# Cross-attention with output projection, residual addition and layer normalisation

A Trainium2 kernel in Tile, and a series of changes to it. Each change is traced through the code, then its result is given.

The kernel handles 64 tiles of 128 query rows, 16 tiles to a batch: the loop over `u` traces tiles 0 to 53 in pairs, and the words of `ORDER` trace the rest through `do`. TensorE runs the projections from high and low float32r halves and the scores against `kct`; VectorE adds the mask and finds each row's extreme, ScalarE takes exponentials with their sums, and GpSimd normalises. VectorE transposes the probabilities in 32 x 32 blocks into "B" tiles, DMAs regroup them into "PT" tiles with the keys on partitions, and `av` multiplies them by `vsb`. The output projection, residual, layernorm and store follow a few tiles behind. Tracked dependencies between reads and writes order the engines and DMAs, and slot counts per tag (two for "PT", eight for "o" and for the PSUM banks) bound how far they run ahead.

## The reference

~~~python
import numpy as np
import jax
import jax.numpy as jnp
def _softmax(x, axis=-1):
    return jax.nn.softmax(x, axis=axis)
def _gelu(x):
    return jax.nn.gelu(x, approximate=True)
def _silu(x):
    return jax.nn.silu(x)
def _sigmoid(x):
    return jax.nn.sigmoid(x)
def _layernorm(x, axis=-1, eps=1e-05):
    m = jnp.mean(x, axis=axis, keepdims=True)
    v = jnp.var(x, axis=axis, keepdims=True)
    return (x - m) / jnp.sqrt(v + eps)
def _scatter_add(tgt, idx, src, axis=0):
    return tgt.at[idx].add(src)
def _segment_sum(src, seg, n):
    return jax.ops.segment_sum(src, seg, n)
kernel_name = 'mk_xattn_seq_d1_seqx_r2_da25b8'
def setup_inputs(seed: int=0):
    np.random.seed(seed)
    _w = jnp.asarray
    def _rec_inputs():
        import jax
        import jax.numpy as jnp
        _rk = jax.random.key(seed)
        x = -0.0002928 + 1 * jax.random.normal(jax.random.fold_in(_rk, 1), (4, 2048, 512), jnp.float32)
        _lenS = 2048 - jax.random.randint(jax.random.fold_in(_rk, 7), (4,), 0, max(1, 2048 // 4) + 1, jnp.int32)
        _lenS2 = 77 - jax.random.randint(jax.random.fold_in(_rk, 8), (4,), 0, max(1, 77 // 4) + 1, jnp.int32)
        _ctx_1024P = jax.random.normal(jax.random.fold_in(_rk, 11), (4, 16, 512), jnp.float32)
        _ctx_1024c = jax.random.dirichlet(jax.random.fold_in(_rk, 511), 0.3 * jnp.ones((16,), jnp.float32), (4, 77))
        _ctx_1024t = jnp.einsum('bsk,bkd->bsd', _ctx_1024c, _ctx_1024P)
        _ctx_1024t = _ctx_1024t * jax.lax.rsqrt(jnp.mean(jnp.square(_ctx_1024t)) + 1e-12) * 0.953939
        ctx_1024 = -1.39393e-06 + 0.999914 * (_ctx_1024t + 0.3 * jax.random.normal(jax.random.fold_in(_rk, 611), (4, 77, 512), jnp.float32))
        _validS = jnp.arange(2048)[None, :] < _lenS[:, None]
        _validS2 = jnp.arange(77)[None, :] < _lenS2[:, None]
        _causal = jnp.tril(jnp.ones((2048, 2048), dtype=bool))
        mask_BxSxS2_bk1 = jnp.broadcast_to(_validS2[:, None, :], (4, 2048, 77))
        return (x, ctx_1024, mask_BxSxS2_bk1)
    x, ctx_1024, mask_BxSxS2_bk1 = _rec_inputs()
    def _L0_xattn_setup():
        import jax, jax.numpy as jnp
        import numpy as np
        B, S, D, H = (2, 1024, 512, 16)
        HD = D // H
        EPS = 1e-05
        key = jax.random.key(seed)
        ks = jax.random.split(key, 9)
        q = jax.random.normal(ks[0], (B, S, D), dtype=jnp.float32)
        k = jax.random.normal(ks[1], (B, S, D), dtype=jnp.float32)
        v = jax.random.normal(ks[2], (B, S, D), dtype=jnp.float32)
        sc = 1.0 / np.sqrt(D)
        wq = jax.random.normal(ks[3], (D, D), dtype=jnp.float32) * sc
        wk = jax.random.normal(ks[4], (D, D), dtype=jnp.float32) * sc
        wv = jax.random.normal(ks[5], (D, D), dtype=jnp.float32) * sc
        wo = jax.random.normal(ks[6], (D, D), dtype=jnp.float32) * sc
        gamma = jnp.ones((D,), dtype=jnp.float32)
        beta = jnp.zeros((D,), dtype=jnp.float32)
        causal = ~jnp.tril(jnp.ones((S, S), dtype=bool))
        mask = jnp.broadcast_to(causal, (B, S, S))
        return {'q': q, 'k': k, 'v': v, 'wq': wq, 'wk': wk, 'wv': wv, 'wo': wo, 'gamma': gamma, 'beta': beta, 'mask': mask}
    _L0_xattn_all = _L0_xattn_setup()
    _L0_xattn_in = {k: v for k, v in _L0_xattn_all.items() if k in ('wq', 'wk', 'wv', 'wo', 'gamma', 'beta')}
    del _L0_xattn_all
    return {'x': x, 'ctx_1024': ctx_1024, 'mask_BxSxS2_bk1': mask_BxSxS2_bk1, 'L0_xattn_wq': _L0_xattn_in['wq'], 'L0_xattn_wk': _L0_xattn_in['wk'], 'L0_xattn_wv': _L0_xattn_in['wv'], 'L0_xattn_wo': _L0_xattn_in['wo'], 'L0_xattn_gamma': _L0_xattn_in['gamma'], 'L0_xattn_beta': _L0_xattn_in['beta']}
def reference(x, ctx_1024, mask_BxSxS2_bk1, L0_xattn_wq, L0_xattn_wk, L0_xattn_wv, L0_xattn_wo, L0_xattn_gamma, L0_xattn_beta):
    import jax
    import jax.numpy as jnp
    def _L0_xattn_ref(q, k, v, wq, wk, wv, wo, gamma, beta, mask):
        import jax, jax.numpy as jnp
        import numpy as np
        B, S, D, H = (2, 1024, 512, 16)
        HD = D // H
        EPS = 1e-05
        Bq, Lq, _ = q.shape
        Lk = k.shape[1]
        qs = (q @ wq).reshape(Bq, Lq, H, HD).transpose(0, 2, 1, 3)
        ks_ = (k @ wk).reshape(Bq, Lk, H, HD).transpose(0, 2, 1, 3)
        vs = (v @ wv).reshape(Bq, Lk, H, HD).transpose(0, 2, 1, 3)
        scores = jnp.einsum('bhqd,bhkd->bhqk', qs, ks_) / jnp.sqrt(jnp.float32(HD))
        scores = jnp.where(mask[:, None, :, :], -jnp.inf, scores)
        attn_w = jax.nn.softmax(scores, axis=-1)
        attn = jnp.einsum('bhqk,bhkd->bhqd', attn_w, vs)
        attn = attn.transpose(0, 2, 1, 3).reshape(Bq, Lq, H * HD)
        out = attn @ wo + q
        mu = jnp.mean(out, axis=-1, keepdims=True)
        var = jnp.mean((out - mu) ** 2, axis=-1, keepdims=True)
        return (out - mu) / jnp.sqrt(var + EPS) * gamma + beta
    x = _L0_xattn_ref(x, ctx_1024, ctx_1024, L0_xattn_wq, L0_xattn_wk, L0_xattn_wv, L0_xattn_wo, L0_xattn_gamma, L0_xattn_beta, mask_BxSxS2_bk1)
    return x
_drawn_inputs = setup_inputs
def setup_inputs(seed=0):
    import zlib
    import numpy as np
    out = dict(_drawn_inputs(seed))
    spreads = {'L0_xattn_gamma': (1.0, 0.2), 'L0_xattn_beta': (0.0, 0.1)}
    factors = {}
    for name, (base, spread) in spreads.items():
        noise = np.random.default_rng([zlib.crc32(name.encode()), seed]).standard_normal(out[name].shape)
        drawn = base * np.exp(spread * noise) if base else spread * noise
        out[name] = jnp.asarray(drawn.astype(out[name].dtype))
    for name, factor in factors.items():
        out[name] = (out[name] * factor).astype(out[name].dtype)
    return out
~~~

## The kernel

This version passes the check below.

~~~python
import contextlib
from contextlib import ExitStack
import concourse.bass as bass
import concourse.tile as tile
from concourse import mybir
from concourse._compat import with_exitstack
F32 = mybir.dt.float32
F32R = mybir.dt.float32r
BF16 = mybir.dt.bfloat16
U8 = mybir.dt.uint8
AF = mybir.ActivationFunctionType
ALU = mybir.AluOpType
AX = mybir.AxisListType
PSUM = bass.MemoryType.PSUM
P = 128
D = 512
H = 16
HD = 32
NK = 77
TAIL_K = 19
NK2 = NK + TAIL_K
NP = H // 2
PW = 160
GH = 4
NG = H // GH
HEADS = [GH * g + j for j in range(GH) for g in range(NG)]
NC_D = D // P
BLK = 256
GRP = 2 * BLK
MASKED = -3.0e38
EPS = 1.0e-5
WARM = 10
NPB = 3
KSCALE = 1.0 / HD**0.5
LATE = 48
CUT = 27
ORDER = """
S54 i31 O49 x50 T54.0 T54.3 e54.0 T54.2 T54.1 e54.3 q58 S55 +49 k47 j31 x51 Q59 t53 e54.1 T55.1 P26.4s e54.2 T55.2
P26.6s P26.9g s49 V25 P26.1s k46 T55.0 x52 u49 e55.2 P26.8s q59 T55.3 P26.5s P26.7g S56 a25.0 r54 P26.10s y49 e55.1
Q63 P26.11s T56.1 n54 T56.0 P26.3s a25.1 e55.0 b25.0 b25.1 f47 t54 e55.3 S57 O51 q63 e56.0 r55 T56.3 n55 w47 T56.2
e56.3 x53 T57.0 T57.1 S58 e57.0 f46 T57.3 O48 t55 e56.2 T57.2 P27.4s e57.1 P27.5g z49 P26.0s P27.10g +51 Q61 w46
e56.1 P26.2g T58.3 P27.6s P27.3g +48 P27.7g P27.8a r56 s48 n56 e57.3 Q62 T58.0 x54 P27.0s s51 e58.0 P27.2s u48 T58.2
w49 T58.1 e58.3 Q60 q61 y48 e57.2 x55 t56 P27.9s e58.2 P27.11s S59 q60 P27.1s r57 q62 V26 n57 e58.1 T59.3 T59.1 r58
X50 T59.0 a26.0 n58 T59.2 e59.0 t57 S60 e59.1 O50 b26.0 P28.3g P28.8s z48 P28.9g a26.1 P28.6s e59.2 T60.1 P28.0g w48
T60.3 P28.2g P28.4s T60.0 e59.3 P28.10s V27 b26.1 P28.11s s50 O52 r59 a27.1 y50 e60.1 T60.2 n59 t58 a27.0 e60.2 S61
b27.1 u50 t59 e60.3 X53 u51 T61.1 P29.10s O53 e60.0 P29.11g b27.0 P28.5s P29.2g T61.0 x56 P28.7a P29.9g +52 P28.1s
e61.1 T61.3 P29.6s x57 S62 s53 P29.7s e61.0 P29.5s O55 T61.2 P29.0s r60 y53 e61.2 P29.3s x58 x59 T62.2 n60 T62.0
P29.1s e61.3 T62.3 S63 T62.1 u53 P29.8a t60 V28 e62.3 P29.4g x60 x61 z50 X54 r61 w50 +55 e62.2 n61 T63.1 X56 T63.0
a28.1 O54 e62.0 s52 t61 u52 e63.1 b28.1 x62 x63 P30.8g P30.7s V29 a28.0 y52 P30.2g P30.10a P30.4s b28.0 P30.0g P30.6s
P30.5a y51 P30.3g O56 z53 P30.11g P30.1s e62.1 T63.2 P30.9g z52 a29.0 r62 a29.1 z51 X57 e63.0 T63.3 n62 w51 w52 s54
O57 e63.2 b29.1 h63.0 b29.0 m63.0 e63.3 t62 u54 V30 h63.1 U62.8s s56 m63.1 U62.9s s57 O59 a30.0 U62.0s u56 U62.4a t63
w53 a30.1 U62.5g U62.2s y54 U63.0a U63.11g U62.10s y56 U62.1g O58 U62.11s U63.1a s55 u57 U63.4s U62.6a U62.7s b30.1
U63.10g z54 U62.3s U63.8a U63.9g b30.0 X60 U63.6g U63.5a U63.7s y55 O61 w54 +59 u55 U63.2s +58 U63.3s z55 y57 w55 O60
s58 s59 u58 +61 u59 s61 W62 y58 W63 c62 s60 u61 X62 c63 d62 u60 d63 O62 y61 y60 z57 y59 X63 z56 z58 O63 z59 z60 s62
w60 z61 s63 u62 w61 w58 w59 y62 w57 u63 w56 y63 z62 z63 w62 w63
"""
@with_exitstack
def xattn_layernorm(
    ctx: ExitStack,
    tc: tile.TileContext,
    x: bass.AP,
    xT: bass.AP,
    xT0: bass.AP,
    ctxT: bass.AP,
    mask: bass.AP,
    wq: bass.AP,
    wk: bass.AP,
    wv: bass.AP,
    wo: bass.AP,
    gamma: bass.AP,
    beta: bass.AP,
    out: bass.AP,
):
    nc = tc.nc
    NB = mask.shape[0]
    TPB = mask.shape[2]
    NT = NB * TPB
    NBLK = NT // 2
    ctx.enter_context(tc.manual_schedule())
    const = ctx.enter_context(tc.tile_pool(name="const", bufs=1))
    sb = ctx.enter_context(tc.tile_pool(name="sb", bufs=2))
    ps = ctx.enter_context(tc.tile_pool(name="ps", bufs=8, space=PSUM))
    def bank(name):
        return ps.tile([P, 512], F32, tag="mm", name=name)
    const.tile([P, 96], F32, name="pad")
    wqh = const.tile([P, NC_D, D], F32R, name="wqh")
    wql = const.tile([P, NC_D, D], F32R, name="wql")
    woh = const.tile([P, NC_D, D], F32R, name="woh")
    wol = const.tile([P, NC_D, D], F32R, name="wol")
    kct = const.tile([P, NG, NB, NK2], F32, name="kct")
    vsb = const.tile([NK2, NB, D], F32, name="vsb")
    gam = const.tile([P, D], F32, name="gam")
    bet = const.tile([P, D], F32, name="bet")
    small = const.tile([P, 128], F32, name="small")
    ident = const.tile([P, D // 2], F32, name="ident")
    warm = ident.bitcast(BF16)
    ident = ident[:, :P]
    mhalf, mneg, gates = small[:, 0:2], small[:, 2:4], small[:, 4:5]
    pbuf = [const.tile([P, NP, PW], F32, name=f"pbuf{i}") for i in range(NPB)]
    vm = small[:NK2, 64:128].rearrange("p (a r) -> p a r", a=2)
    stage_a = sb.tile([P, 2, NC_D, D], F32, tag="PT", name="stage_a")
    stage_b = sb.tile([P, 2, NC_D, D], F32, tag="PT", name="stage_b")
    ctx_f = sb.tile([P, NC_D, NB, NK2], F32, tag="B", name="ctx_f")
    ctx_h = sb.tile([P, NC_D, NB, NK2], F32R, tag="B", name="ctx_h")
    wvh = [sb.tile([P, D], F32R, tag="o", bufs=8, name=f"wvh{c}") for c in range(NC_D)]
    wv2 = [sb.tile([P, 2, D], F32R, tag=t, name=f"wvl{t}") for t in ("AH", "AL")]
    wvl = [wv2[c // 2][:, c % 2] for c in range(NC_D)]
    ctx_2 = [sb.tile([P, 2, NB, NK2], F32R, tag=t, name=f"ctx_l{t}") for t in ("AH", "AL")]
    ctx_s = [[ctx_h[:, c], ctx_2[c // 2][:, c % 2]] for c in range(NC_D)]
    def wview(w, c):
        return w[c * P : (c + 1) * P, :]
    def split(hi, lo, src):
        nc.scalar.copy(hi, src)
        nc.vector.tensor_tensor(lo, src, hi.bitcast(F32), ALU.subtract)
    def keys_of(h):
        return slice(TAIL_K, NK2) if h % 2 == 0 else slice(0, NK)
    fx, gx, qd, qp, bat, pts = {}, {}, {}, {}, {}, {}
    scs, nmax, sums, bts, at, pas = {}, {}, {}, {}, {}, {}
    od, pos, mvs, rns, vd, ris, ends = {}, {}, {}, {}, {}, {}, []
    def load_xT(g, c):
        fx[g, c] = sb.tile([P, 2, GRP], F32, tag="xtf", name=f"xtf_{g}_{c}")
        nc.sync.dma_start(fx[g, c], xT[g, :, c : c + 2])
    def cast_xT(g, c):
        if g not in gx:
            gx[g] = [sb.tile([P, NC_D, GRP], F32R, tag=t, name=f"{t}_{g}") for t in ("xth", "xtl")]
        nc.scalar.copy(gx[g][0][:, c : c + 2], fx[g, c])
    def split_xT(g, c):
        h, l = (a[:, c : c + 2] for a in gx[g])
        nc.gpsimd.tensor_tensor(l, fx.pop((g, c)), h.bitcast(F32), ALU.subtract)
    def q_rows(pq, m, g, rs):
        h, l = gx[g]
        n = 0
        for c in range(NC_D):
            for w, r in ((wqh, h), (wqh, l), (wql, h)):
                nc.tensor.matmul(pq, w[:, c, m * P : (m + 1) * P], r[:, c, rs], start=(n == 0), stop=(n == 11))
                n += 1
    def q_visit(g, m):
        if g not in qd:
            qd[g] = sb.tile([P, NG, GRP], F32, tag="q", name=f"q_{g}")
        pq = qp[g, m] = bank(f"pq_{g}_{m}")
        if g:
            q_rows(pq, m, g, slice(0, GRP))
        else:
            for i in range(2):
                q_rows(pq[:, i * BLK : (i + 1) * BLK], m + i, 0, slice(BLK, GRP))
    def q_evac(g, m):
        pq = qp.pop((g, m))
        if g:
            nc.vector.tensor_copy(qd[g][:, m, :], pq)
        else:
            nc.vector.tensor_copy(qd[0][:, m : m + 2, BLK:], pq.rearrange("p (m r) -> p m r", m=2))
    def keys_part(pks, m, cs):
        for c in cs:
            n = 0
            for w, i in ((woh, 0), (woh, 1), (wol, 0)):
                nc.tensor.matmul(
                    pks[m][:, : NB * (NK + 1)],
                    w[:, c, m * P : (m + 1) * P],
                    ctx_s[c][i][:, :, : NK + 1],
                    start=(c == 0 and n == 0),
                    stop=(c == NC_D - 1 and n == 2),
                )
                n += 1
    def keys_evac(pks, m):
        for i, eng in ((m, nc.scalar), (m + 1, nc.vector)):
            pk = pks[i][:, : NB * (NK + 1)].rearrange("p (b k) -> p b k", b=NB)[:, :, :NK]
            for dst, src in ((kct[:, i, :, TAIL_K:], pk), (kct[:, i, :, :TAIL_K], pk[:, :, NK - TAIL_K :])):
                if eng is nc.scalar:
                    eng.activation(dst, src, AF.Copy, scale=KSCALE)
                else:
                    eng.tensor_scalar(dst, src, KSCALE, None, ALU.mult)
    def value_rows():
        vi = sb.tile([NK2, 2, 32], F32, tag="o", bufs=8, name="vi")
        for q0 in range(0, NK2, 32):
            for a, (z0, z1) in enumerate(((NK, NK2), (NK - TAIL_K, NK))):
                nc.vector.memset(vi[q0 : q0 + 32, a], 1.0)
                lo, hi = max(z0, q0), min(z1, q0 + 32)
                if lo < hi:
                    nc.vector.memset(vi[q0 : q0 + 32, a, lo - q0 : hi - q0], 0.0)
        nc.vector.transpose(vm, vi)
    def values(b):
        pv = bank(f"pv_{b}")
        n = 0
        for c in range(NC_D):
            for i, v in ((0, wvh), (0, wvl), (1, wvh)):
                nc.tensor.matmul(pv[:NK2, :], ctx_s[c][i][:, b, :], v[c], start=(n == 0), stop=(n == 11))
                n += 1
        vd[b] = pv
    def values_evac(b):
        pv = vd.pop(b)[:NK2].rearrange("p (q a d) -> p q a d", a=2, d=HD)
        for a in range(2):
            nc.vector.tensor_scalar(
                vsb[:, b].rearrange("p (q a d) -> p q a d", a=2, d=HD)[:, :, a], pv[:, :, a], vm[:, a, 0:1], None, ALU.mult
            )
    def load_wv():
        for c in range(NC_D):
            nc.sync.dma_start(stage_b[:, 0, c], wview(wv, c))
            nc.gpsimd.dma_start(wvh[c], wview(wv, c))
    def gate(src):
        nc.gpsimd.tensor_copy(gates, src)
    def split_wv():
        for c in range(NC_D):
            nc.vector.tensor_tensor(wvl[c], stage_b[:, 0, c], wvh[c].bitcast(F32), ALU.subtract)
    def load_wo():
        for c in range(NC_D):
            nc.sync.dma_start(stage_b[:, 1, c], wview(wo, c))
        nc.gpsimd.dma_start(woh, wo.rearrange("(c p) e -> p c e", p=P))
        nc.sync.dma_start(gam, gamma.to_broadcast((P, D)))
        nc.sync.dma_start(bet, beta.to_broadcast((P, D)))
    def split_wo(c):
        nc.vector.tensor_tensor(wol[:, c], stage_b[:, 1, c], woh[:, c].bitcast(F32), ALU.subtract)
    def load_mask(b):
        m8 = sb.tile([P, TPB, NK], U8, tag="m8", bufs=1, name=f"m8_{b}")
        nc.sync.dma_start(m8, mask[b])
        mb = sb.tile([P, TPB, NK2], BF16, tag="mb", name=f"mb_{b}")
        nz = sb.tile([P, TPB], F32, tag="nz", name=f"nz_{b}")
        bat[b] = (mb, nz, m8)
    def mask_bias(b, ts=slice(0, TPB)):
        mb, nz, m8 = bat[b]
        nc.vector.tensor_scalar(mb[:, ts, TAIL_K:], m8[:, ts], MASKED, None, ALU.mult)
        nc.vector.tensor_scalar(mb[:, ts, :TAIL_K], m8[:, ts, NK - TAIL_K :], MASKED, None, ALU.mult)
    def mask_nan(b):
        mb, nz, m8 = bat[b]
        nc.vector.tensor_reduce(nz, m8, AX.X, ALU.min)
        nc.vector.tensor_scalar(nz, nz, 3.0e38, 10.0, ALU.mult, ALU.mult)
        nc.vector.tensor_scalar(nz, nz, 0.0, EPS, ALU.mult, ALU.add)
    def scores(t):
        qs = qd[t // 4]
        nmax[t] = sb.tile([P, H], F32, tag="nm", bufs=3, name=f"nm_{t}")
        sums[t] = sb.tile([P, H], F32, tag="sum", bufs=3, name=f"sum_{t}")
        sc = scs[t] = [bank(f"sc_{t}_{j}") for j in range(GH)]
        for g in range(NG):
            for half in range(0, P, P // 2):
                for j in range(GH):
                    q = slice(HD * j, HD * (j + 1))
                    r0 = (t % 4) * P + half
                    nc.tensor.matmul(
                        sc[j][half : half + P // 2, g * NK : (g + 1) * NK],
                        qs[q, g, r0 : r0 + P // 2],
                        kct[q, g, t // TPB, keys_of(j)],
                        start=True,
                        stop=True,
                    )
    def maxima(t, lo, hi):
        pb = pbuf[t % NPB]
        mb = bat[t // TPB][0]
        nm = nmax[t]
        for h in HEADS[lo:hi]:
            g, j = divmod(h, GH)
            nc.vector.tensor_tensor_reduce(
                pb[:, h // 2, (h % 2) * NK : (h % 2 + 1) * NK],
                scs[t][j][:, g * NK : (g + 1) * NK],
                mb[:, t % TPB, keys_of(h)],
                -1.0,
                3.0e38,
                ALU.add,
                ALU.min,
                accum_out=nm[:, h : h + 1],
            )
    def exps(t, lo, hi):
        pb = pbuf[t % NPB]
        for h in HEADS[lo:hi]:
            nc.scalar.activation(
                pb[:, h // 2, (h % 2) * NK : (h % 2 + 1) * NK],
                pb[:, h // 2, (h % 2) * NK : (h % 2 + 1) * NK],
                AF.Exp,
                bias=nmax[t][:, h : h + 1],
                scale=-1.0,
                accum_out=sums[t][:, h : h + 1],
            )
    def recip(t):
        ris[t] = sb.tile([P, H], F32, tag="ri", bufs=3, name=f"ri_{t}")
        nc.vector.reciprocal(ris[t], sums[t])
    def normalise(t):
        pv = pbuf[t % NPB][:, :, : 2 * NK].rearrange("p q (a k) -> p q a k", a=2)
        rv = ris[t].rearrange("p (q a) -> p q a", a=2)[:, :, :, None]
        nc.gpsimd.tensor_tensor(pv, pv, rv.to_broadcast((P, NP, 2, NK)), ALU.mult)
    def half_view(ap, r):
        return ap.rearrange("p (g r a) -> p g r a", r=2, a=2)[:, :, r]
    def recip_half(t, r):
        if t not in ris:
            ris[t] = sb.tile([P, H], F32, tag="ri", bufs=3, name=f"ri_{t}")
        nc.vector.reciprocal(half_view(ris[t], r), half_view(sums[t], r))
    def normalise_half(t, r):
        pv = pbuf[t % NPB].rearrange("p (g r) w -> p g r w", r=2)[:, :, r, : 2 * NK]
        pv = pv.rearrange("p g (a k) -> p g a k", a=2)
        rv = half_view(ris[t], r)[:, :, :, None]
        nc.gpsimd.tensor_tensor(pv, pv, rv.to_broadcast((P, NG, 2, NK)), ALU.mult)
    def transp(t):
        b, tt = divmod(t, 2)
        if b not in bts:
            bts[b] = sb.tile([P, 5, 2 * NP * 32], F32, tag="B", name=f"B_{b}")
        if b < NBLK - 1:
            bt = bts[b].rearrange("p c (q t r) -> p c q t r", q=NP, t=2)[:, :, :, tt, :]
        else:
            bt = bts[b].rearrange("p c (t q r) -> p c q t r", q=NP, t=2)[:, :, :, tt, :]
        nc.vector.transpose(
            bt.rearrange("p c q r -> p q c r"),
            pbuf[t % NPB].rearrange("p q (c r) -> p q c r", c=5),
        )
    def regroup_part(b, n, queue, cols=slice(0, 2 * NP * 32)):
        if b not in pts:
            pts[b] = sb.tile([P, 4, 2, 2 * NP * 32], F32, tag="PT", name=f"PT_{b}")
        c, i = divmod(n, 4)
        bt = bts[b][32 * i : 32 * i + 32, :, cols]
        src = bt[:, 2:3].to_broadcast((32, 2, cols.stop - cols.start)) if c == 2 else bt[:, c : c + 4 : 3]
        queue.dma_start(pts[b][32 * c : 32 * c + 32, i, :, cols], src)
    def regroup(b):
        for n in range(12):
            regroup_part(b, n, nc.sync)
    def regroup_tile(t, n, queue):
        tt = t % 2
        regroup_part(t // 2, n, queue, slice(tt * NP * 32, (tt + 1) * NP * 32))
    def av(b):
        pt = pts[b].rearrange("p i a (q t r) -> p i a q t r", q=NP, t=2)
        for i in range(2):
            pas[b, i] = bank(f"pa_{b}_{i}")
        for g in range(NG):
            for j in range(GH):
                h = g * GH + j
                nc.tensor.matmul(
                    pas[b, g // 2][HD * j : HD * (j + 1), (g % 2) * BLK : (g % 2 + 1) * BLK],
                    vsb[:, 2 * b // TPB, HD * h : HD * (h + 1)],
                    pt[:NK2, :, h % 2, h // 2].rearrange("p i t r -> p t i r"),
                    start=True,
                    stop=True,
                )
    def av_tile(t):
        b, tt = divmod(t, 2)
        pt = pts[b].rearrange("p i a (t q r) -> p i a t q r", q=NP, t=2)
        pas[b, tt] = bank(f"pa_{b}_{tt}")
        for g in range(NG):
            for j in range(GH):
                h = g * GH + j
                nc.tensor.matmul(
                    pas[b, tt][HD * j : HD * (j + 1), g * P : (g + 1) * P],
                    vsb[:, t // TPB, HD * h : HD * (h + 1)],
                    pt[:NK2, :, h % 2, tt, h // 2],
                    start=True,
                    stop=True,
                )
    def at_part(b, k, i, by_tile):
        if by_tile:
            return at[b][k][:, :, i * P : (i + 1) * P], pas[b, i].rearrange("p (m r) -> p m r", m=NG)
        return at[b][k][:, 2 * i : 2 * i + 2], pas[b, i].rearrange("p (m r) -> p m r", m=2)
    def av_hi(b, i, by_tile=False):
        if b not in at:
            at[b] = [sb.tile([P, NG, BLK], F32R, tag=t, name=f"{t}_{b}") for t in ("AH", "AL")]
        nc.scalar.copy(*at_part(b, 0, i, by_tile))
    def av_lo(b, i, by_tile=False):
        hv, pv = at_part(b, 0, i, by_tile)
        nc.vector.tensor_tensor(at_part(b, 1, i, by_tile)[0], pv, hv.bitcast(F32), ALU.subtract)
    def load_x(t):
        if t < NT - 8:
            od[t] = sb.tile([P, D], F32, tag="o", bufs=8, name=f"o_{t}")
        elif t < NT - 4:
            if not ends:
                ends.append(sb.tile([P, NC_D, GRP], F32R, tag="xth", name="o_end").bitcast(F32))
            od[t] = ends[0][:, t % 4]
        else:
            if t % 2 == 0:
                ends.append(sb.tile([P, 2, GRP], F32, tag="xtf", name=f"o_end_{t}"))
            od[t] = ends[-1][:, t % 2]
        nc.sync.dma_start(od[t], x[t * P : (t + 1) * P, :])
    def resid(t):
        pos[t] = bank(f"po_{t}")
        nc.tensor.matmul(pos[t], ident, od[t], start=True, stop=False)
    def o_proj(t):
        b, tt = divmod(t, 2)
        rs = slice(tt * P, tt * P + P)
        ah, al = at[b]
        first = t not in pos
        if first:
            pos[t] = bank(f"po_{t}")
        for c in range(NC_D):
            for n, (a, w) in enumerate(((ah, woh), (ah, wol), (al, woh))):
                nc.tensor.matmul(
                    pos[t],
                    a[:, c, rs],
                    w[:, c, :],
                    start=(first and c == 0 and n == 0),
                    stop=(c == NC_D - 1 and n == 2),
                )
    def residual(t):
        nc.vector.tensor_tensor(od[t], pos.pop(t), od[t], ALU.add)
    def moments(t):
        b, tt = divmod(t, 2)
        st = sb.tile([P, 6], F32, tag="st", bufs=3, name=f"st_{t}")
        nc.vector.bn_stats(st, od[t])
        if tt == 0:
            mvs[b] = sb.tile([P, 2, 2], F32, tag="mv", bufs=3, name=f"mv_{b}")
            rns[b] = sb.tile([P, 2, 2], F32, tag="rn", bufs=3, name=f"rn_{b}")
        mv, rn = mvs[b], rns[b]
        nc.vector.bn_aggr(mv[:, tt, :], st)
        nz = bat[t // TPB][1]
        if tt == 1:
            k = (t - 1) % TPB
            nc.gpsimd.tensor_tensor(rn[:, 0, :], mv[:, :, 1], nz[:, k : k + 2], ALU.add)
            nc.gpsimd.tensor_tensor(rn[:, 0, :], rn[:, 0, :], mhalf, ALU.pow)
            nc.gpsimd.tensor_tensor(rn[:, 1, :], mv[:, :, 0], rn[:, 0, :], ALU.mult)
            nc.gpsimd.tensor_tensor(rn[:, 1, :], rn[:, 1, :], mneg, ALU.mult)
    def scale(t):
        o = od[t]
        tt = t % 2
        rn = rns[t // 2]
        nc.scalar.activation(o, o, AF.Identity, bias=rn[:, 1, tt : tt + 1], scale=rn[:, 0, tt : tt + 1])
    def affine(t):
        o = od[t]
        nc.gpsimd.tensor_tensor(o, o, gam, ALU.mult)
        nc.gpsimd.tensor_tensor(o, o, bet, ALU.add)
    def store(t):
        nc.sync.dma_start(out[t * P : (t + 1) * P, :], od.pop(t))
    def moments_one(t):
        st = sb.tile([P, 6], F32, tag="st", bufs=3, name=f"st_{t}")
        nc.vector.bn_stats(st, pos.get(t, od[t]))
        mvs[t, 1] = sb.tile([P, 4], F32, tag="mvt", bufs=64 - LATE, name=f"mvt_{t}")
        nc.vector.bn_aggr(mvs[t, 1][:, :2], st)
    def rsqrt_one(t):
        mv = mvs[t, 1]
        k = t % TPB
        nc.gpsimd.tensor_tensor(mv[:, 2:3], mv[:, 1:2], bat[t // TPB][1][:, k : k + 1], ALU.add)
        nc.gpsimd.tensor_tensor(mv[:, 2:3], mv[:, 2:3], mhalf[:, :1], ALU.pow)
    def centre(t):
        nc.vector.scalar_tensor_tensor(od[t], pos.pop(t, od[t]), mvs[t, 1][:, 0:1], gam, ALU.subtract, ALU.mult)
    def finish(t):
        nc.vector.scalar_tensor_tensor(od[t], od[t], mvs[t, 1][:, 2:3], bet, ALU.mult, ALU.add)
    nc.vector.memset(warm, 0.0)
    nc.gpsimd.memset(mhalf, -0.5)
    nc.gpsimd.memset(mneg, -1.0)
    for pb in pbuf:
        nc.gpsimd.memset(pb[:, :, 2 * NK :], 0.0)
    pw = bank("pw")
    for i in range(WARM):
        nc.tensor.matmul(pw, warm[:, :P], warm, start=True, stop=True)
    for c in range(0, NC_D, 2):
        fx[0, c] = sb.tile([P, 2, GRP], F32, tag="xtf", name=f"xtf_0_{c}")
    gx[0] = [sb.tile([P, NC_D, GRP], F32R, tag=t, name=f"{t}_0") for t in ("xth", "xtl")]
    qd[0] = sb.tile([P, NG, GRP], F32, tag="q", name="q_0")
    x0h, x0l = (a[:, :, :BLK] for a in gx[0])
    f0 = {c: fx[0, c].rearrange("p c r -> p (c r)").rearrange("p (h c r) -> p h c r", h=2, c=2) for c in (0, 2)}
    for c in range(0, NC_D, 2):
        nc.sync.dma_start(f0[c][:, 0], xT0[0, :, c : c + 2])
        nc.sync.dma_start(stage_a[:, 0, c], wview(wq, c))
        nc.sync.dma_start(stage_a[:, 0, c + 1], wview(wq, c + 1))
    for c in range(0, NC_D, 2):
        nc.sync.dma_start(ctx_f[:, c : c + 2], ctxT[:, c : c + 2])
    for c in range(NC_D):
        nc.sync.dma_start(stage_a[:, 1, c], wview(wk, c))
    load_mask(0)
    for c in range(0, NC_D, 2):
        nc.sync.dma_start(f0[c][:, 1], xT0[1, :, c : c + 2])
    value_rows()
    pq0 = [bank(f"pq_0_{m}") for m in range(NG)]
    for c in range(NC_D):
        split(x0h[:, c], x0l[:, c], f0[c // 2 * 2][:, 0, c % 2])
        split(wqh[:, c], wql[:, c], stage_a[:, 0, c])
        for m in range(NG):
            for n, (w, r) in enumerate(((wqh, x0h), (wqh, x0l), (wql, x0h))):
                nc.tensor.matmul(
                    pq0[m][:, :BLK],
                    w[:, c, m * P : (m + 1) * P],
                    r[:, c, :],
                    start=(c == 0 and n == 0),
                    stop=(c == NC_D - 1 and n == 2),
                )
    for c in range(NC_D):
        split(ctx_s[c][0], ctx_s[c][1], ctx_f[:, c])
        split(woh[:, c], wol[:, c], stage_a[:, 1, c])
    for m in range(0, NG, 2):
        nc.scalar.copy(qd[0][:, m, :BLK], pq0[m][:, :BLK])
        nc.vector.tensor_copy(qd[0][:, m + 1, :BLK], pq0[m + 1][:, :BLK])
    pks = [bank(f"pk_{m}") for m in range(NG)]
    for c in range(NC_D):
        for m in range(NG):
            keys_part(pks, m, (c,))
    for c in range(0, NC_D, 2):
        split(*(a[:, c : c + 2, BLK:] for a in gx[0]), f0[c][:, 1])
    q_visit(0, 0)
    mask_bias(0, slice(0, 1))
    gate(stage_a[:, 1, NC_D - 1, D - 1 :])
    load_wv()
    for m in range(0, NG, 2):
        keys_evac(pks, m)
    for c in range(0, NC_D, 2):
        fx[1, c] = stage_a[:, 0, c : c + 2]
        nc.sync.dma_start(fx[1, c], xT[1, :, c : c + 2])
    for c in range(0, NC_D, 2):
        load_xT(2, c)
    NGRP = NT // 4
    early = {0: [(0, 2)], 1: [(1, 0), (1, 1)], 2: [(1, 2), (1, 3)]}
    casts = {0: [(1, 0), (1, 2)], 2: [(2, 0), (2, 2)]}
    def visits(u):
        return early.get(u) or [divmod(u + 5, 4)] * (u + 5 < 4 * NGRP)
    def pieces(u):
        return casts.get(u) or [((u + 8) // 4, u % 4)] * (u + 8 < 4 * NGRP)
    evac = [(0, 0)]
    for u in range(0, 2 * CUT, 2):
        n = u // 2
        m, k = divmod(u, TPB)
        for q in pieces(u + 2):
            if u >= 4:
                load_xT(*q)
        for t in (u - 4, u - 3):
            if t >= 0:
                load_x(t)
        scores(u)
        maxima(u, 0, H // 2)
        for q in evac:
            q_evac(*q)
        maxima(u, H // 2, H)
        for q in pieces(u):
            cast_xT(*q)
        exps(u, 0, H)
        for v in list(vd):
            values_evac(v)
        for q in pieces(u):
            split_xT(*q)
        if u == 0:
            mask_bias(0, slice(1, TPB))
            split_wv()
        if u >= 6:
            o_proj(u - 6)
        for v in {2: (0,), 4: (2, 3)}.get(u, ()):
            values(v)
        for q in visits(u):
            q_visit(*q)
        if u >= 6:
            residual(u - 6)
            moments(u - 6)
        if u == 4:
            transp(2)
        if u == 2:
            load_xT(*pieces(4)[0])
        if u:
            transp(u - 1)
            regroup(n - 1)
        if u >= 8:
            scale(u - 8)
            scale(u - 7)
        if u >= 8:
            affine(u - 8)
        for q in visits(u):
            q_evac(*q)
        if u == 0:
            load_wo()
            nc.gpsimd.memset(ident, 0.0)
            nc.gpsimd.affine_select(ident, ident, [[-1, P]], ALU.not_equal, 1.0, base=0, channel_multiplier=1)
        if u == 2:
            split_wo(0)
            split_wo(1)
        if k == TPB - 6 and m + 1 < NB:
            load_mask(m + 1)
        if k == TPB - 4 and m + 1 < NB:
            mask_bias(m + 1)
        if k == TPB - 2 and m + 1 < NB:
            mask_nan(m + 1)
        recip(u)
        if u >= 4:
            av(n - 2)
            av_hi(n - 2, 0)
            av_hi(n - 2, 1)
        scores(u + 1)
        maxima(u + 1, 0, H // 4)
        if u >= 4:
            av_lo(n - 2, 0)
        maxima(u + 1, H // 4, H // 2)
        if u >= 4:
            av_lo(n - 2, 1)
        maxima(u + 1, H // 2, H)
        normalise(u)
        if u >= 8:
            affine(u - 7)
        for v in list(vd):
            values_evac(v)
        exps(u + 1, 0, H // 4)
        exps(u + 1, H // 4, H)
        if u >= 5:
            o_proj(u - 5)
        if u >= 5:
            residual(u - 5)
        if u != 2:
            transp(u)
        for v in {2: (1,)}.get(u, ()):
            values(v)
        evac = visits(u + 1)
        for q in evac:
            q_visit(*q)
        if u >= 5:
            moments(u - 5)
        if u == 0:
            mask_nan(0)
        if u == 2:
            split_wo(2)
            split_wo(3)
        recip(u + 1)
        normalise(u + 1)
        if u >= 8:
            store(u - 8)
            store(u - 7)
    tile_ops = {
        "S": scores, "r": recip, "n": normalise, "t": transp, "W": av_tile, "x": load_x, "X": resid, "O": o_proj,
        "+": residual, "u": rsqrt_one, "y": centre, "z": finish, "k": scale, "f": affine, "w": store,
    }
    tile_parts = {"T": maxima, "e": exps}
    visits = {"Q": q_visit, "q": q_evac}
    inputs = {"g": load_xT, "i": cast_xT, "j": split_xT}
    q4, by = H // 4, {"s": nc.sync, "a": nc.scalar, "g": nc.gpsimd}
    def do(op, k, part=0, queue="s"):
        if op in tile_ops:
            tile_ops[op](k)
        elif op in tile_parts:
            tile_parts[op](k, q4 * part, q4 * part + q4)
        elif op == "s":
            (moments_one if k >= LATE else moments)(k)
        elif op in "hm":
            (recip_half if op == "h" else normalise_half)(k, part)
        elif op in visits:
            visits[op](*divmod(k, 4))
        elif op in inputs:
            inputs[op](k // 2, k % 2 * 2)
        elif op == "P":
            regroup_part(k, part, by[queue])
        elif op == "U":
            regroup_tile(k, part, by[queue])
        elif op == "V":
            av(k)
        elif op in "ab":
            (av_hi if op == "a" else av_lo)(k, part)
        else:
            (av_hi if op == "c" else av_lo)(k // 2, k % 2, True)
    for word in ORDER.split():
        op, (k, part) = word[0], (word[1:] + ".").split(".")[:2]
        queue = part[-1:] if part[-1:].isalpha() else ""
        do(op, int(k), int(part[: len(part) - len(queue)] or 0), queue or "s")
def kernel(
    x,
    ctx_1024,
    mask_BxSxS2_bk1,
    L0_xattn_wq,
    L0_xattn_wk,
    L0_xattn_wv,
    L0_xattn_wo,
    L0_xattn_gamma,
    L0_xattn_beta,
):
    import numpy as np
    import concourse.bacc as bacc
    from concourse.bass_utils import run_bass_kernel_spmd
    x = np.asarray(x)
    c = np.asarray(ctx_1024)
    mk = np.asarray(mask_BxSxS2_bk1)
    B, S, Dm = x.shape
    NKc = c.shape[1]
    N = B * S
    xf = np.ascontiguousarray(x.reshape(N, Dm))
    arrays = {
        "x": xf,
        "xT": np.ascontiguousarray(xf.reshape(N // GRP, GRP, Dm // P, P).transpose(0, 3, 2, 1)),
        "xT0": np.ascontiguousarray(xf[:GRP].reshape(2, BLK, Dm // P, P).transpose(0, 3, 2, 1)),
        "ctxT": np.ascontiguousarray(
            np.concatenate([c, c[:, NK - TAIL_K :]], 1).reshape(B, NK2, Dm // P, P).transpose(3, 2, 0, 1)
        ),
        "mask": np.ascontiguousarray(mk.reshape(B, S // P, P, NKc).transpose(0, 2, 1, 3)),
        "wq": np.ascontiguousarray(L0_xattn_wq),
        "wk": np.ascontiguousarray(L0_xattn_wk),
        "wv": np.ascontiguousarray(L0_xattn_wv),
        "wo": np.ascontiguousarray(L0_xattn_wo),
        "gamma": np.ascontiguousarray(L0_xattn_gamma).reshape(1, Dm),
        "beta": np.ascontiguousarray(L0_xattn_beta).reshape(1, Dm),
    }
    nc = bacc.Bacc("TRN2", target_bir_lowering=False, num_devices=1, dynamic_dma_scratch_size=8192)
    args = [
        nc.dram_tensor(n, a.shape, mybir.dt.from_np(a.dtype), kind="ExternalInput").ap() for n, a in arrays.items()
    ]
    o = nc.dram_tensor("out", (N, Dm), F32, kind="ExternalOutput").ap()
    with tile.TileContext(nc, schedule_with_timeline_sim=True) as tc:
        xattn_layernorm(tc, *args, o)
    r = run_bass_kernel_spmd(nc, [arrays], core_ids=[0])
    return r.results[0]["out"].reshape(B, S, Dm)
~~~

## The check

Each version is built for the chip and then run in the instruction-level simulator with its race detector on. The run must end, and the outputs must be finite and agree with the reference within bounds. A version can fail by a data race (a PSUM bank conflict among them), a semaphore race, a deadlock, NaN or inf, wrong values, a read of memory that it has not written, or a refusal by the build. The simulator fills memory that was never written with NaN and refuses most reads of bytes that still belong to an earlier tile. Tile gives a tile its slot at its first write; tiles of one tag take their slots in the order in which the code first writes them, while other ready work may be reordered; a deadlock over slots is found when the kernel is built.

## Change 1, to the kernel above

~~~diff
--- before.py
+++ after.py
@@ -88,16 +88,15 @@
     woh = const.tile([P, NC_D, D], F32R, name="woh")
     wol = const.tile([P, NC_D, D], F32R, name="wol")
     kct = const.tile([P, NG, NB, NK2], F32, name="kct")
-    vsb = const.tile([NK2, NB, D], F32, name="vsb")
+    vsb = const.tile([P, NB, D], F32, name="vsb")
     gam = const.tile([P, D], F32, name="gam")
     bet = const.tile([P, D], F32, name="bet")
     small = const.tile([P, 128], F32, name="small")
     ident = const.tile([P, D // 2], F32, name="ident")
-    warm = ident.bitcast(BF16)
+    warm, zero = ident.bitcast(BF16), ident[:, P:]
     ident = ident[:, :P]
     mhalf, mneg, gates = small[:, 0:2], small[:, 2:4], small[:, 4:5]
     pbuf = [const.tile([P, NP, PW], F32, name=f"pbuf{i}") for i in range(NPB)]
-    vm = small[:NK2, 64:128].rearrange("p (a r) -> p a r", a=2)
     stage_a = sb.tile([P, 2, NC_D, D], F32, tag="PT", name="stage_a")
     stage_b = sb.tile([P, 2, NC_D, D], F32, tag="PT", name="stage_b")
     ctx_f = sb.tile([P, NC_D, NB, NK2], F32, tag="B", name="ctx_f")
@@ -169,29 +168,34 @@
                     eng.activation(dst, src, AF.Copy, scale=KSCALE)
                 else:
                     eng.tensor_scalar(dst, src, KSCALE, None, ALU.mult)
+    def place(b, c):
+        return 32 * ((3 * b + c) % 4)
     def value_rows():
-        vi = sb.tile([NK2, 2, 32], F32, tag="o", bufs=8, name="vi")
-        for q0 in range(0, NK2, 32):
-            for a, (z0, z1) in enumerate(((NK, NK2), (NK - TAIL_K, NK))):
-                nc.vector.memset(vi[q0 : q0 + 32, a], 1.0)
-                lo, hi = max(z0, q0), min(z1, q0 + 32)
-                if lo < hi:
-                    nc.vector.memset(vi[q0 : q0 + 32, a, lo - q0 : hi - q0], 0.0)
-        nc.vector.transpose(vm, vi)
-    def values(b):
-        pv = bank(f"pv_{b}")
+        vi = sb.tile([P, NB, 2, 32], F32, tag="o", bufs=8, name="vi")
+        vt = sb.tile([P, NB, 2, 32], F32, tag="o", bufs=8, name="vt")
+        nc.gpsimd.memset(vi, 1.0)
+        for b in range(NB):
+            nc.gpsimd.memset(vi[place(b, 1) : place(b, 1) + 32, b, 1, NK - TAIL_K - 32 :], 0.0)
+            nc.gpsimd.memset(vi[place(b, 2) : place(b, 2) + 32, b, 0, NK - 64 :], 0.0)
+            nc.gpsimd.memset(vi[place(b, 2) : place(b, 2) + 32, b, 1, : NK - 64], 0.0)
+            nc.gpsimd.memset(vi[place(b, 3) : place(b, 3) + 32, b], 0.0)
+        nc.vector.transpose(vt.rearrange("p b a r -> p (b a r)"), vi.rearrange("p b a r -> p (b a r)"))
+        vd["rows"] = vt
+    def values(i):
+        pv = bank(f"pv_{i}")
         n = 0
         for c in range(NC_D):
-            for i, v in ((0, wvh), (0, wvl), (1, wvh)):
-                nc.tensor.matmul(pv[:NK2, :], ctx_s[c][i][:, b, :], v[c], start=(n == 0), stop=(n == 11))
+            for k, v in ((0, wvh), (0, wvl), (1, wvh)):
+                keys = ctx_s[c][k].rearrange("p b k -> p (b k)")[:, i * P : (i + 1) * P]
+                nc.tensor.matmul(pv, keys, v[c], start=(n == 0), stop=(n == 11))
                 n += 1
-        vd[b] = pv
-    def values_evac(b):
-        pv = vd.pop(b)[:NK2].rearrange("p (q a d) -> p q a d", a=2, d=HD)
-        for a in range(2):
-            nc.vector.tensor_scalar(
-                vsb[:, b].rearrange("p (q a d) -> p q a d", a=2, d=HD)[:, :, a], pv[:, :, a], vm[:, a, 0:1], None, ALU.mult
-            )
+        vd[i] = pv
+    def values_evac(i):
+        pv = vd.pop(i).rearrange("p (q a d) -> p q a d", a=2, d=HD)
+        for b, p0, p1 in {0: ((0, 0, P), (1, 96, P)), 1: ((1, 0, 96), (2, 64, P)), 2: ((2, 0, 64), (3, 0, P))}[i]:
+            vb = vsb[p0:p1, b].rearrange("p (q a d) -> p q a d", a=2, d=HD)
+            for a in range(2):
+                nc.vector.tensor_scalar(vb[:, :, a], pv[p0:p1, :, a], vd["rows"][p0:p1, b, a, 0:1], None, ALU.mult)
     def load_wv():
         for c in range(NC_D):
             nc.sync.dma_start(stage_b[:, 0, c], wview(wv, c))
@@ -301,10 +305,15 @@
     def regroup_part(b, n, queue, cols=slice(0, 2 * NP * 32)):
         if b not in pts:
             pts[b] = sb.tile([P, 4, 2, 2 * NP * 32], F32, tag="PT", name=f"PT_{b}")
+            if 2 * b % TPB in (0, 2):
+                r0 = place(2 * b // TPB, 3)
+                blank = pts[b][r0 : r0 + 32].rearrange("p i a (n w) -> p (i a n) w", w=P)
+                nc.sync.dma_start(blank, zero[r0 : r0 + 32, None, :].to_broadcast(blank.shape))
         c, i = divmod(n, 4)
         bt = bts[b][32 * i : 32 * i + 32, :, cols]
         src = bt[:, 2:3].to_broadcast((32, 2, cols.stop - cols.start)) if c == 2 else bt[:, c : c + 4 : 3]
-        queue.dma_start(pts[b][32 * c : 32 * c + 32, i, :, cols], src)
+        r0 = place(2 * b // TPB, c)
+        queue.dma_start(pts[b][r0 : r0 + 32, i, :, cols], src)
     def regroup(b):
         for n in range(12):
             regroup_part(b, n, nc.sync)
@@ -321,7 +330,7 @@
                 nc.tensor.matmul(
                     pas[b, g // 2][HD * j : HD * (j + 1), (g % 2) * BLK : (g % 2 + 1) * BLK],
                     vsb[:, 2 * b // TPB, HD * h : HD * (h + 1)],
-                    pt[:NK2, :, h % 2, h // 2].rearrange("p i t r -> p t i r"),
+                    pt[:, :, h % 2, h // 2].rearrange("p i t r -> p t i r"),
                     start=True,
                     stop=True,
                 )
@@ -335,7 +344,7 @@
                 nc.tensor.matmul(
                     pas[b, tt][HD * j : HD * (j + 1), g * P : (g + 1) * P],
                     vsb[:, t // TPB, HD * h : HD * (h + 1)],
-                    pt[:NK2, :, h % 2, tt, h // 2],
+                    pt[:, :, h % 2, tt, h // 2],
                     start=True,
                     stop=True,
                 )
@@ -511,7 +520,7 @@
         for q in pieces(u):
             cast_xT(*q)
         exps(u, 0, H)
-        for v in list(vd):
+        for v in [v for v in vd if v != "rows"]:
             values_evac(v)
         for q in pieces(u):
             split_xT(*q)
@@ -520,7 +529,7 @@
             split_wv()
         if u >= 6:
             o_proj(u - 6)
-        for v in {2: (0,), 4: (2, 3)}.get(u, ()):
+        for v in {2: (0,), 4: (2,)}.get(u, ()):
             values(v)
         for q in visits(u):
             q_visit(*q)
@@ -570,7 +579,7 @@
         normalise(u)
         if u >= 8:
             affine(u - 7)
-        for v in list(vd):
+        for v in [v for v in vd if v != "rows"]:
             values_evac(v)
         exps(u + 1, 0, H // 4)
         exps(u + 1, H // 4, H)
~~~

Values are computed in three full 128-row matmul groups over the packed context, and each batch's keys sit at rotated 32-row offsets in `vsb` and `pts`, with all 128 rows contracted. Two things are to be checked: whether `vt` keeps its "o" slot until the last `values_evac` has read it, and whether every row of each "PT" tile that `av` and `av_tile` read has been written in that tile.

`value_rows` puts `vi` and `vt` in "o", which has 8 slots. The four `wvh` tiles and the two tiles that `load_x` fills at `u` = 4 make eight. The ninth comes at `u` = 6, after the last `values_evac`, which drains `values(2)` in the second evacuation loop of `u` = 4. `vt` keeps its slot through its last read.

`av` now reads `pt[:, ...]`, 128 rows. In batch 0 `regroup_part` writes `place(0, c)` for `c` = 0, 1, 2, which is rows 0 to 95. `blank` adds rows 96 to 127 only when `2 * b % TPB in (0, 2)`, so for `b` = 0 and 1; `b` = 2 gives 4.

`pts[2]` is a fresh tile of `tag="PT"`, first written at `u` = 6. `av(1)` is still to be traced, so it takes the slot of `pts[0]`, which `av(0)` read at `u` = 4. At `u` = 8 `av(2)` reads rows 96 to 127, which `pts[0]` wrote and `pts[2]` did not. The simulator refuses them. A chip would find that tile's zeros against zero rows of `vsb`, without harm.

Verdict: it reads memory that it has not written, or goes out of bounds.

Result: the version read memory that it had not written, or went out of bounds.

~~~text
RuntimeError: Attempt to read data for sbuf tensor PT_2_1181 (id: 88) accessed memory that's potentially conflicting with
  - PT_0_694 (line 307, id: 58)
~~~

## Change 2, to the kernel above

~~~diff
--- before.py
+++ after.py
@@ -88,18 +88,18 @@
     woh = const.tile([P, NC_D, D], F32R, name="woh")
     wol = const.tile([P, NC_D, D], F32R, name="wol")
     kct = const.tile([P, NG, NB, NK2], F32, name="kct")
-    vsb = const.tile([NK2, NB, D], F32, name="vsb")
+    vsb = const.tile([P, NB, D], F32, name="vsb")
     gam = const.tile([P, D], F32, name="gam")
     bet = const.tile([P, D], F32, name="bet")
     small = const.tile([P, 128], F32, name="small")
     ident = const.tile([P, D // 2], F32, name="ident")
-    warm = ident.bitcast(BF16)
+    warm, zero = ident.bitcast(BF16), ident[:, P:]
     ident = ident[:, :P]
     mhalf, mneg, gates = small[:, 0:2], small[:, 2:4], small[:, 4:5]
     pbuf = [const.tile([P, NP, PW], F32, name=f"pbuf{i}") for i in range(NPB)]
-    vm = small[:NK2, 64:128].rearrange("p (a r) -> p a r", a=2)
     stage_a = sb.tile([P, 2, NC_D, D], F32, tag="PT", name="stage_a")
     stage_b = sb.tile([P, 2, NC_D, D], F32, tag="PT", name="stage_b")
+    stages = (stage_a, stage_b)
     ctx_f = sb.tile([P, NC_D, NB, NK2], F32, tag="B", name="ctx_f")
     ctx_h = sb.tile([P, NC_D, NB, NK2], F32R, tag="B", name="ctx_h")
     wvh = [sb.tile([P, D], F32R, tag="o", bufs=8, name=f"wvh{c}") for c in range(NC_D)]
@@ -169,29 +169,34 @@
                     eng.activation(dst, src, AF.Copy, scale=KSCALE)
                 else:
                     eng.tensor_scalar(dst, src, KSCALE, None, ALU.mult)
+    def place(b, c):
+        return 32 * ((3 * b + c) % 4)
     def value_rows():
-        vi = sb.tile([NK2, 2, 32], F32, tag="o", bufs=8, name="vi")
-        for q0 in range(0, NK2, 32):
-            for a, (z0, z1) in enumerate(((NK, NK2), (NK - TAIL_K, NK))):
-                nc.vector.memset(vi[q0 : q0 + 32, a], 1.0)
-                lo, hi = max(z0, q0), min(z1, q0 + 32)
-                if lo < hi:
-                    nc.vector.memset(vi[q0 : q0 + 32, a, lo - q0 : hi - q0], 0.0)
-        nc.vector.transpose(vm, vi)
-    def values(b):
-        pv = bank(f"pv_{b}")
+        vi = sb.tile([P, NB, 2, 32], F32, tag="o", bufs=8, name="vi")
+        vt = sb.tile([P, NB, 2, 32], F32, tag="o", bufs=8, name="vt")
+        nc.gpsimd.memset(vi, 1.0)
+        for b in range(NB):
+            nc.gpsimd.memset(vi[place(b, 1) : place(b, 1) + 32, b, 1, NK - TAIL_K - 32 :], 0.0)
+            nc.gpsimd.memset(vi[place(b, 2) : place(b, 2) + 32, b, 0, NK - 64 :], 0.0)
+            nc.gpsimd.memset(vi[place(b, 2) : place(b, 2) + 32, b, 1, : NK - 64], 0.0)
+            nc.gpsimd.memset(vi[place(b, 3) : place(b, 3) + 32, b], 0.0)
+        nc.vector.transpose(vt.rearrange("p b a r -> p (b a r)"), vi.rearrange("p b a r -> p (b a r)"))
+        vd["rows"] = vt
+    def values(i):
+        pv = bank(f"pv_{i}")
         n = 0
         for c in range(NC_D):
-            for i, v in ((0, wvh), (0, wvl), (1, wvh)):
-                nc.tensor.matmul(pv[:NK2, :], ctx_s[c][i][:, b, :], v[c], start=(n == 0), stop=(n == 11))
+            for k, v in ((0, wvh), (0, wvl), (1, wvh)):
+                keys = ctx_s[c][k].rearrange("p b k -> p (b k)")[:, i * P : (i + 1) * P]
+                nc.tensor.matmul(pv, keys, v[c], start=(n == 0), stop=(n == 11))
                 n += 1
-        vd[b] = pv
-    def values_evac(b):
-        pv = vd.pop(b)[:NK2].rearrange("p (q a d) -> p q a d", a=2, d=HD)
-        for a in range(2):
-            nc.vector.tensor_scalar(
-                vsb[:, b].rearrange("p (q a d) -> p q a d", a=2, d=HD)[:, :, a], pv[:, :, a], vm[:, a, 0:1], None, ALU.mult
-            )
+        vd[i] = pv
+    def values_evac(i):
+        pv = vd.pop(i).rearrange("p (q a d) -> p q a d", a=2, d=HD)
+        for b, p0, p1 in {0: ((0, 0, P), (1, 96, P)), 1: ((1, 0, 96), (2, 64, P)), 2: ((2, 0, 64), (3, 0, P))}[i]:
+            vb = vsb[p0:p1, b].rearrange("p (q a d) -> p q a d", a=2, d=HD)
+            for a in range(2):
+                nc.vector.tensor_scalar(vb[:, :, a], pv[p0:p1, :, a], vd["rows"][p0:p1, b, a, 0:1], None, ALU.mult)
     def load_wv():
         for c in range(NC_D):
             nc.sync.dma_start(stage_b[:, 0, c], wview(wv, c))
@@ -300,11 +305,16 @@
         )
     def regroup_part(b, n, queue, cols=slice(0, 2 * NP * 32)):
         if b not in pts:
-            pts[b] = sb.tile([P, 4, 2, 2 * NP * 32], F32, tag="PT", name=f"PT_{b}")
+            pts[b] = stages[b % 2].rearrange("p i a n -> p (i a n)").rearrange("p (i a n) -> p i a n", i=4, a=2)
+            if 2 * b % TPB in (0, 2):
+                r0 = place(2 * b // TPB, 3)
+                blank = pts[b][r0 : r0 + 32].rearrange("p i a (n w) -> p (i a n) w", w=P)
+                nc.sync.dma_start(blank, zero[r0 : r0 + 32, None, :].to_broadcast(blank.shape))
         c, i = divmod(n, 4)
         bt = bts[b][32 * i : 32 * i + 32, :, cols]
         src = bt[:, 2:3].to_broadcast((32, 2, cols.stop - cols.start)) if c == 2 else bt[:, c : c + 4 : 3]
-        queue.dma_start(pts[b][32 * c : 32 * c + 32, i, :, cols], src)
+        r0 = place(2 * b // TPB, c)
+        queue.dma_start(pts[b][r0 : r0 + 32, i, :, cols], src)
     def regroup(b):
         for n in range(12):
             regroup_part(b, n, nc.sync)
@@ -321,7 +331,7 @@
                 nc.tensor.matmul(
                     pas[b, g // 2][HD * j : HD * (j + 1), (g % 2) * BLK : (g % 2 + 1) * BLK],
                     vsb[:, 2 * b // TPB, HD * h : HD * (h + 1)],
-                    pt[:NK2, :, h % 2, h // 2].rearrange("p i t r -> p t i r"),
+                    pt[:, :, h % 2, h // 2].rearrange("p i t r -> p t i r"),
                     start=True,
                     stop=True,
                 )
@@ -335,7 +345,7 @@
                 nc.tensor.matmul(
                     pas[b, tt][HD * j : HD * (j + 1), g * P : (g + 1) * P],
                     vsb[:, t // TPB, HD * h : HD * (h + 1)],
-                    pt[:NK2, :, h % 2, tt, h // 2],
+                    pt[:, :, h % 2, tt, h // 2],
                     start=True,
                     stop=True,
                 )
@@ -511,7 +521,7 @@
         for q in pieces(u):
             cast_xT(*q)
         exps(u, 0, H)
-        for v in list(vd):
+        for v in [v for v in vd if v != "rows"]:
             values_evac(v)
         for q in pieces(u):
             split_xT(*q)
@@ -520,7 +530,7 @@
             split_wv()
         if u >= 6:
             o_proj(u - 6)
-        for v in {2: (0,), 4: (2, 3)}.get(u, ()):
+        for v in {2: (0,), 4: (2,)}.get(u, ()):
             values(v)
         for q in visits(u):
             q_visit(*q)
@@ -570,7 +580,7 @@
         normalise(u)
         if u >= 8:
             affine(u - 7)
-        for v in list(vd):
+        for v in [v for v in vd if v != "rows"]:
             values_evac(v)
         exps(u + 1, 0, H // 4)
         exps(u + 1, H // 4, H)
~~~

This packs the value projection into three 128-row groups, rotates each batch's key rows through `place`, and builds every `pts[b]` as a view of `stage_a` or `stage_b`. Two things are to be checked: whether the rows at `place(batch, 3)` in both stages stay zero through every block of that batch, and whether `values_evac` fills all 128 rows of each `vsb` batch before `av` reads it.

A batch has eight blocks, and `2 * b % TPB in (0, 2)` selects its first two, one in each stage. They blank rows 96, 64, 32 and 0 onward for batches 0 to 3. The twelve parts of a block write `place(batch, 0)` to `place(batch, 2)`, the other 96 rows, so the zeros last through the batch. Their source `zero` is columns 128 to 255 of the `ident` tile, cleared through `warm`; the later `ident` writes stop at column 127. Each stage stays one tile, and `regroup(b)` at pass `n` = `b` + 1 is traced after `av(b - 2)` at `n` = `b`, which gives a write-after-read edge. The `P` and `U` words of `ORDER` for block `b` likewise come after `av(b - 2)`.

The packed context has 4 x 96 = 384 columns, three groups of 128. `values_evac(0)` writes batch 0 rows 0 to 127 and batch 1 rows 96 to 127. Group 1 adds batch 1 rows 0 to 95 and batch 2 rows 64 to 127; group 2 adds batch 2 rows 0 to 63 and all of batch 3. Group 0 is drained at `u` = 2, the others at `u` = 4. `av(0)` at `u` = 4 needs batch 0 alone, and `av(8)` first needs batch 1 at `u` = 20.

Verdict: it passes the check.

Result: the version passed the check.

## Change 3, on top of change 2

~~~diff
--- before.py
+++ after.py
@@ -92,8 +92,9 @@
     gam = const.tile([P, D], F32, name="gam")
     bet = const.tile([P, D], F32, name="bet")
     small = const.tile([P, 128], F32, name="small")
+    zero = const.tile([P, 128], F32, name="zero")
     ident = const.tile([P, D // 2], F32, name="ident")
-    warm, zero = ident.bitcast(BF16), ident[:, P:]
+    warm = ident.bitcast(BF16)
     ident = ident[:, :P]
     mhalf, mneg, gates = small[:, 0:2], small[:, 2:4], small[:, 4:5]
     pbuf = [const.tile([P, NP, PW], F32, name=f"pbuf{i}") for i in range(NPB)]
~~~

This makes `zero` a separate constant tile instead of the upper half of `ident`. Two things are to be checked: whether the constant pool with the added tile still fits in SBUF beside the `sb` pool, and whether every element of `zero` is written before the `blank` DMA in `regroup_part` reads it.

Per partition `const` holds `pad` 384 B, four split weights 32,768, `kct` 6,144, `vsb` 8,192, `gam` and `bet` 4,096, `small` 512, `ident` 1,024 and `pbuf` 15,360: 68,480 B. `zero` adds 128 x 4 = 512, making 68,992.

With slots padded to 32 B, `sb` needs "PT" 32,768, "B" 20,480, "o" 16,384, "AH" and "AL" 16,384, "xtf" 8,192, "xth" and "xtl" 32,768, "q" 16,384, "mb" 6,144, "m8" 1,248, and 1,504 for the eight small tags: 152,256 B. The Trainium skill's page "SBUF — State Buffer" gives 224 KiB active per partition, and `dynamic_dma_scratch_size=8192` takes 8 KiB, leaving 221,184. After `const` no more than 152,192 B are free, 64 fewer than `sb` needs. The version it starts from has 512 more.

As to contents, `nc.vector.memset(warm, 0.0)` still covers only the 1,024 B of `ident`, so the `blank` DMA would read an unwritten tile. The pool is placed while the kernel is built, so the space fault is met there.

Verdict: the build refuses it.

Result: the version was refused by the build.

~~~text
ValueError: Not enough space for pool "sb" with 148.6875 kb per partition, max_allocated=0 in MemoryType.SB. There was 148.46875 kb per partition left
  Pool allocated at kernel.py:81
  line 688, in kernel: xattn_layernorm(tc, *args, o)
~~~

## Change 4, on top of change 2

~~~diff
--- before.py
+++ after.py
@@ -305,7 +305,7 @@
         )
     def regroup_part(b, n, queue, cols=slice(0, 2 * NP * 32)):
         if b not in pts:
-            pts[b] = stages[b % 2].rearrange("p i a n -> p (i a n)").rearrange("p (i a n) -> p i a n", i=4, a=2)
+            pts[b] = sb.tile([P, 4, 2, 2 * NP * 32], F32, tag="PT", name=f"PT_{b}")
             if 2 * b % TPB in (0, 2):
                 r0 = place(2 * b // TPB, 3)
                 blank = pts[b][r0 : r0 + 32].rearrange("p i a (n w) -> p (i a n) w", w=P)
~~~

This allocates a new "PT" tile for each `pts[b]` in place of a view of `stage_a` or `stage_b`, and keeps the blanking DMA's condition. Two things are to be checked: whether the rows at `place(batch, 3)` are written in every `pts[b]` that `av` or `av_tile` reads, and whether the last reads of `stage_a` and `stage_b` precede the first writes of the tiles taking their slots.

In batch 0 `place(0, 3)` is row 96. `regroup_part` writes rows 0 to 95 of `pts[b]` with its twelve parts, and `blank` writes rows 96 to 127 under `2 * b % TPB in (0, 2)`, which holds for `b` = 0 and 1 of the batch's eight blocks. Every `pts[b]` is now its own `sb.tile`, while `av` reads `pt[:, ...]`, all 128 rows. For `b` = 2 to 7 the last 32 rows are read without a write in that tile.

`stage_a` is last read by `split_xT` at `u` = 0, and `regroup(0)` first writes `pts[0]` at `u` = 2. `stage_b` is last read by `split_wo(3)` at `u` = 2, and `pts[1]` starts at `u` = 4. This handover holds.

"PT" has two slots. `regroup(2)` at `u` = 6 is traced before `av(1)`, so `pts[2]` takes the slot of `pts[0]`, finished by `av(0)` at `u` = 4. `av(2)` at `u` = 8 then reads rows 96 to 127 still belonging to `pts[0]`, which the simulator refuses. On a chip those bytes are that tile's zeros and meet zero rows of `vsb`, so the product is unharmed.

Verdict: it reads memory that it has not written, or goes out of bounds.

Result: the version read memory that it had not written, or went out of bounds.

~~~text
RuntimeError: Attempt to read data for sbuf tensor PT_2_1181 (id: 88) accessed memory that's potentially conflicting with
  - PT_0_694 (line 308, id: 58)
~~~

## Change 5, on top of change 2

~~~diff
--- before.py
+++ after.py
@@ -193,10 +193,15 @@
         vd[i] = pv
     def values_evac(i):
         pv = vd.pop(i).rearrange("p (q a d) -> p q a d", a=2, d=HD)
-        for b, p0, p1 in {0: ((0, 0, P), (1, 96, P)), 1: ((1, 0, 96), (2, 64, P)), 2: ((2, 0, 64), (3, 0, P))}[i]:
+        spans = {0: ((0, 0, P), (1, 96, P)), 1: ((1, 0, 96), (2, 64, P)), 2: ((2, 0, 64), (3, 0, P))}[i]
+        for n, (b, p0, p1) in enumerate(spans):
             vb = vsb[p0:p1, b].rearrange("p (q a d) -> p q a d", a=2, d=HD)
             for a in range(2):
-                nc.vector.tensor_scalar(vb[:, :, a], pv[p0:p1, :, a], vd["rows"][p0:p1, b, a, 0:1], None, ALU.mult)
+                keep = vd["rows"][p0:p1, b, a, 0:1]
+                if n == 0:
+                    nc.vector.tensor_scalar(vb[:, :, a], pv[p0:p1, :, a], keep, None, ALU.mult)
+                else:
+                    nc.scalar.activation(vb[:, :, a], pv[p0:p1, :, a], AF.Identity, scale=keep)
     def load_wv():
         for c in range(NC_D):
             nc.sync.dma_start(stage_b[:, 0, c], wview(wv, c))
@@ -213,7 +218,7 @@
         nc.sync.dma_start(gam, gamma.to_broadcast((P, D)))
         nc.sync.dma_start(bet, beta.to_broadcast((P, D)))
     def split_wo(c):
-        nc.vector.tensor_tensor(wol[:, c], stage_b[:, 1, c], woh[:, c].bitcast(F32), ALU.subtract)
+        nc.gpsimd.tensor_tensor(wol[:, c], stage_b[:, 1, c], woh[:, c].bitcast(F32), ALU.subtract)
     def load_mask(b):
         m8 = sb.tile([P, TPB, NK], U8, tag="m8", bufs=1, name=f"m8_{b}")
         nc.sync.dma_start(m8, mask[b])
@@ -555,9 +560,6 @@
             load_wo()
             nc.gpsimd.memset(ident, 0.0)
             nc.gpsimd.affine_select(ident, ident, [[-1, P]], ALU.not_equal, 1.0, base=0, channel_multiplier=1)
-        if u == 2:
-            split_wo(0)
-            split_wo(1)
         if k == TPB - 6 and m + 1 < NB:
             load_mask(m + 1)
         if k == TPB - 4 and m + 1 < NB:
@@ -578,6 +580,9 @@
             av_lo(n - 2, 1)
         maxima(u + 1, H // 2, H)
         normalise(u)
+        if u == 2:
+            for c in range(3):
+                split_wo(c)
         if u >= 8:
             affine(u - 7)
         for v in [v for v in vd if v != "rows"]:
@@ -599,11 +604,10 @@
             moments(u - 5)
         if u == 0:
             mask_nan(0)
-        if u == 2:
-            split_wo(2)
-            split_wo(3)
         recip(u + 1)
         normalise(u + 1)
+        if u == 2:
+            split_wo(3)
         if u >= 8:
             store(u - 8)
             store(u - 7)
~~~

This moves the second span of each `values_evac` to ScalarE and all `split_wo` calls to GpSimd at other points of the same loop pass. Two things are to be checked: whether `split_wo` reads `stage_b[:, 1]` before `regroup` overwrites it and fills `wol` before `o_proj` uses it, and whether the `activation` with `scale=keep` masks the same rows as the multiply it replaces.

`split_wo(0)` to `split_wo(2)` now follow `normalise(u)` at `u` = 2, and `split_wo(3)` follows `normalise(u + 1)` of the same pass. `stage_b` next changes at `u` = 4, when `regroup(1)` writes `pts[1]`, so its DMAs carry write-after-read edges to all four subtractions. `o_proj` first runs at `u` = 6 and waits on the four writes of `wol`. The operands `stage_b`, `woh` and `wol` are in SBUF, within GpSimd's reach.

`keep` is the same slice `vd["rows"][p0:p1, b, a, 0:1]` on either engine, 1 or 0 per row. The Trainium skill's page "ScalarE: Activation LUTs" gives `func(scale * in + bias)`, so `AF.Identity` with `scale=keep` is the product it replaces, over the same rows: 96 to 127, 64 to 127 and 0 to 127 for the three groups.

Both engines read one bank, in each group with shared quadrants (96 to 127, then 64 to 95, then 0 to 63). Access tracking serialises any two engines' accesses to the same bank of a tensor, so they do not collide. `av` waits on both writers of `vsb`.

Verdict: it passes the check.

Result: the version passed the check.
